# A change to a kernel

A Trainium2 kernel in Tile. Each change is traced through the code before it is run; then its result is given, and at the end why.

## The inputs

The reference program's inputs, by name, type and shape:

~~~text
L0_attn_hidden_states: float32 [4, 256, 512]
L0_attn_Wq: float32 [4096, 512]
L0_attn_bq: float32 [4096]
L0_attn_Wk: float32 [1024, 512]
L0_attn_bk: float32 [1024]
L0_attn_Wv: float32 [1024, 512]
L0_attn_bv: float32 [1024]
L0_attn_Wo: float32 [512, 4096]
L0_attn_M: float32 [8, 128, 128]
L0_attn_z: float32 [8, 128]
L0_ffn_W_base: float32 [512, 512]
L0_ffn_b_base: float32 [512]
L0_ffn_W_router: float32 [8, 512]
L0_ffn_A: float32 [8, 16, 512]
L0_ffn_B: float32 [8, 512, 16]
L1_attn_in_proj_w: float32 [18560, 512]
L1_attn_conv_w: float32 [10240, 1, 4]
L1_attn_conv_b: float32 [10240]
L1_attn_dt_bias: float32 [128]
L1_attn_A_log: float32 [128]
L1_attn_D: float32 [128]
L1_attn_norm_w: float32 [8192]
L1_attn_out_proj_w: float32 [512, 8192]
L1_ffn_W_up: float32 [512, 512]
L1_ffn_gate_w: float32 [4, 512]
L1_ffn_expert_bias: float32 [4]
L1_ffn_lora_A: float32 [4, 8, 512]
L1_ffn_lora_B: float32 [4, 512, 8]
~~~

## The kernel

This version passes the check below. Parts that the changes do not touch are left out, as marked.

~~~python
from collections import deque
from contextlib import ExitStack, nullcontext
import concourse.bass as bass
import concourse.tile as tile
from concourse import mybir
from concourse.masks import make_identity, make_lower_triangular, make_upper_triangular
from concourse._compat import with_exitstack
F32 = mybir.dt.float32
AF = mybir.ActivationFunctionType
ALU = mybir.AluOpType
AX = mybir.AxisListType
P = 128
NTOK = 1024
DM = 512
KT = DM // P
NT = NTOK // P
NKV = 8
NG = 4
NB = 4
SEQ = 256
NPAIR = 64
NGRP = 8
PPG = NPAIR // NGRP
INTER = 8192
TAPS = 4
T_GATE, T_X, T_B, T_C, T_DT = 0, 64, 128, 136, 144
@with_exitstack
def model_kernel(ctx: ExitStack, tc: tile.TileContext, a: dict, out: bass.AP):
    nc = tc.nc
    const = ctx.enter_context(tc.tile_pool(name="const", bufs=1))
    small = ctx.enter_context(tc.tile_pool(name="small", bufs=NT))
    winp = ctx.enter_context(tc.tile_pool(name="winp", bufs=2))
    woutp = ctx.enter_context(tc.tile_pool(name="woutp", bufs=6))
    dram = ctx.enter_context(tc.tile_pool(name="dram", bufs=1, space=bass.MemoryType.DRAM))
    x = []
    x_d = dram.tile([NTOK, DM], F32, tag="x_d", name="x_d")
    xnT = const.tile([P, KT, NTOK], F32, tag="xnT", name="xnT")
    ident = const.tile([P, P], F32, tag="ident", name="ident")
    make_identity(nc, ident)
    tri_le = const.tile([P, P], F32, tag="tri_le", name="tri_le")
    make_upper_triangular(nc, tri_le)
    tri_gt = const.tile([P, P], F32, tag="tri_gt", name="tri_gt")
    make_lower_triangular(nc, tri_gt, diag=False)
    ones = const.tile([P, 1], F32, tag="ones", name="ones")
    nc.vector.memset(ones, 1.0)
    eps = const.tile([P, 1], F32, tag="eps", name="eps")
    nc.vector.memset(eps, 1e-5)
    rank = const.tile([P, 8], F32, tag="rank", name="rank")
    for e in range(8):
        nc.vector.memset(rank[:, e : e + 1], float(8 - e))
    def toks(t):
        return slice(t * P, (t + 1) * P)
    def flat(ps):
        return ps.rearrange("p a b -> p (a b)")
    def chunks(ap):
        return ap.rearrange("p (b c l) -> p b c l", c=2, l=P)
    def mm_features(ps, w, nfeat=KT):
        for n in range(2):
            for k in range(nfeat):
                nc.tensor.matmul(
                    ps[:, n, :],
                    lhsT=w[:, k, :],
                    rhs=xnT[:, k, n * 512 : (n + 1) * 512],
                    start=(k == 0),
                    stop=(k == nfeat - 1),
                )
    def layernorm(t, psum, xnp, on_act=False):
        st = small.tile([P, 6], F32, tag="ln_st", name=f"ln_st{t}")
        nc.vector.bn_stats(st, x[t])
        mv = small.tile([P, 2], F32, tag="ln_mv", name=f"ln_mv{t}")
        nc.vector.bn_aggr(mv, st)
        sd = small.tile([P, 1], F32, tag="ln_sd", name=f"ln_sd{t}")
        nc.scalar.activation(sd, mv[:, 1:2], AF.Sqrt, bias=eps, scale=1.0)
        rs = small.tile([P, 1], F32, tag="ln_rs", name=f"ln_rs{t}")
        nc.vector.reciprocal(rs, sd)
        xn = xnp.tile([P, DM], F32, tag="xn", name=f"xn{t}")
        if on_act:
            sh = small.tile([P, 1], F32, tag="ln_sh", name=f"ln_sh{t}")
            nc.vector.tensor_scalar(sh, mv[:, 0:1], rs, -1.0, ALU.mult, ALU.mult)
            nc.scalar.activation(xn, x[t], AF.Identity, bias=sh, scale=rs)
        else:
            nc.vector.tensor_scalar(xn, x[t], mv[:, 0:1], rs, ALU.subtract, ALU.mult)
        ps = psum.tile([P, 512], F32, tag="mm1", name=f"ln_ps{t}")
        for k in range(KT):
            nc.tensor.transpose(ps[:, toks(k)], xn[:, toks(k)], ident)
        nc.scalar.copy(xnT[:, :, toks(t)], ps.rearrange("p (k t) -> p k t", k=KT))
    def bcast(ap, shape):
        return ap.unsqueeze(len(shape) - 1).to_broadcast(shape)
    def bcast_mid(ap, shape):
        return ap.unsqueeze(1).to_broadcast(shape)
    def first_max(pool, v, E, name):
        sh = [P, NT, E]
        mx = pool.tile([P, NT], F32, tag="fm_mx", name=f"{name}_mx")
        nc.vector.tensor_reduce(mx, v, AX.X, ALU.max)
        sc = pool.tile(sh, F32, tag="fm_sc", name=f"{name}_sc")
        nc.vector.tensor_tensor(sc, v, bcast(mx, sh), ALU.is_equal)
        nc.vector.tensor_tensor(sc, sc, bcast_mid(rank[:, :E], sh), ALU.mult)
        ms = pool.tile([P, NT], F32, tag="fm_ms", name=f"{name}_ms")
        nc.vector.tensor_reduce(ms, sc, AX.X, ALU.max)
        oh = pool.tile(sh, F32, tag="fm_oh", name=f"{name}_oh")
        nc.vector.tensor_tensor(oh, sc, bcast(ms, sh), ALU.is_equal)
        return mx, oh
    def lora_mixture(name, E, R, w_base, w_cat, w_up, route, psum, pool, done, ready=None):
        ER = E * R
        lg = pool.tile([P, NT, E], F32, tag="lg", name=f"{name}_lg")
        h = pool.tile([P, NT, P], F32, tag="e", name=f"{name}_h")
        if ER < P:
            nc.gpsimd.memset(h, 0.0)
        for t in range(NT):
            if ready:
                ready(t)
            ps = psum.tile([P, 512], F32, tag="mm1", name=f"{name}_psl{t}")
# ... lines 113 to 122 left out
        hT = pool.tile([P, NTOK], F32, tag="sig", name=f"{name}_hT")
        def base(t):
            ps = psum.tile([P, 512], F32, tag="mm1", name=f"{name}_pso{t}")
            for k in range(KT):
                nc.tensor.matmul(
                    ps,
                    lhsT=xnT[:, k, toks(t)],
                    rhs=w_base[k // 2][:, k % 2, :] if isinstance(w_base, list) else w_base[:, k, :],
                    start=(k == 0),
                    stop=False,
                )
            return ps
        ahead = 3
        held = {t: base(t) for t in range(ahead)}
# ... lines 137 to 139 left out
        ps = psum.tile([P, 2, 512], F32, tag="mm2", name=f"{name}_psT")
# ... lines 141 to 149 left out
    with ExitStack() as c0:
        cw = c0.enter_context(tc.tile_pool(name="w0", bufs=1))
        wqp = c0.enter_context(tc.tile_pool(name="wq0", bufs=3))
        stg = c0.enter_context(tc.tile_pool(name="stg0", bufs=2))
        act = c0.enter_context(tc.tile_pool(name="act0", bufs=2))
        xp = c0.enter_context(tc.tile_pool(name="x0", bufs=1))
        xns = c0.enter_context(tc.tile_pool(name="xn0", bufs=4))
        psum = c0.enter_context(tc.tile_pool(name="ps0", bufs=2, space=bass.MemoryType.PSUM))
        psum1 = c0.enter_context(tc.tile_pool(name="ps01", bufs=4, space=bass.MemoryType.PSUM))
        class Both:
            @staticmethod
            def tile(shape, dt, tag, name):
                return (psum if tag == "mm2" else psum1).tile(shape, dt, tag=tag, name=name)
        for t in range(NT):
            x.append(xp.tile([P, DM], F32, tag=f"x{t}", name=f"x{t}"))
            (nc.scalar if t % 2 else nc.sync).dma_start(out=x[t], in_=a["x"][toks(t), :])
        def load_wq(h):
            w = wqp.tile([P, KT, P], F32, tag="wq", name=f"wq{h}")
            nc.sync.dma_start(out=w, in_=a["wq"][h])
            return w
        wq = {h: load_wq(h) for h in range(3)}
        bq = cw.tile([P, NKV], F32, tag="bq", name="bq")
        nc.sync.dma_start(out=bq, in_=a["bq"])
        mem = cw.tile([P, NKV, P + 1], F32, tag="mem", name="mem")
        nc.sync.dma_start(out=mem, in_=a["M"])
        wo = cw.tile([P, NKV, DM], F32, tag="wo", name="wo")
        for h in range(NKV):
            s = stg.tile([P, NG, DM], F32, tag="wo_s", name=f"wo_s{h}")
            if h < 2:
                nc.gpsimd.tensor_copy(s[:, 0, 0:1], x[NT - 1][:, 0:1])
            nc.gpsimd.dma_start(out=s, in_=a["wo"][h])
            nc.gpsimd.tensor_tensor(wo[:, h, :], s[:, 0, :], s[:, 1, :], ALU.add)
            nc.gpsimd.tensor_tensor(wo[:, h, :], wo[:, h, :], s[:, 2, :], ALU.add)
            nc.gpsimd.tensor_tensor(wo[:, h, :], wo[:, h, :], s[:, 3, :], ALU.add)
        f0_base = cw.tile([P, KT, DM], F32, tag="f0_base", name="f0_base")
        f0_cat = cw.tile([P, KT, 136], F32, tag="f0_cat", name="f0_cat")
        f0_up = cw.tile([P, DM], F32, tag="f0_up", name="f0_up")
        f0_bias = cw.tile([P, DM], F32, tag="f0_bias", name="f0_bias")
        nc.gpsimd.dma_start(out=f0_cat, in_=a["f0_cat"])
        nc.gpsimd.dma_start(out=f0_base, in_=a["f0_base"])
        nc.gpsimd.dma_start(out=f0_up, in_=a["f0_up"])
        nc.gpsimd.dma_start(out=f0_bias, in_=a["f0_bias"].to_broadcast([P, DM]))
        for t in range(NT):
            layernorm(t, Both, xns, on_act=t % 3 != 0)
        ret = [cw.tile([P, NTOK], F32, tag=f"ret{h}", name=f"ret{h}") for h in range(NKV)]
        sig, rtok = {}, {}
        def queries(h):
            w = wq.pop(h)
            ps = Both.tile([P, 2, 512], F32, "mm2", f"ps_q{h}")
            mm_features(ps, w)
            if h + 3 < NKV:
                wq[h + 3] = load_wq(h + 3)
            e = act.tile([P, NTOK], F32, tag="e", name=f"e{h}")
            nc.vector.tensor_scalar(e, flat(ps), bq[:, h : h + 1], 0.0, ALU.add, ALU.min)
            s = act.tile([P, NTOK], F32, tag="sig", name=f"sig{h}")
# ... lines 205 to 208 left out
        def retrieve(h):
            s = sig.pop(h)
            r = act.tile([P, NT, P], F32, tag="rtok", name=f"rtok{h}")
            for t0 in range(0, NT, 3):
                n = min(3, NT - t0)
                ps = Both.tile([P, 512], F32, "mm1", f"ps_n{h}_{t0}")
# ... lines 215 to 219 left out
                rd = small.tile([P, 3], F32, tag="rd", name=f"rd{h}_{t0}")[:, :n]
# ... lines 221 to 224 left out
        def turn(h):
            r = rtok.pop(h)
            for half in range(2):
                ps = Both.tile([P, 512], F32, "mm1", f"ps_t{h}_{half}")
                for i in range(4):
                    nc.tensor.transpose(ps[:, toks(i)], r[:, half * 4 + i, :], ident)
                nc.scalar.copy(ret[h][:, half * 512 : (half + 1) * 512], ps)
# ... lines 232 to 238 left out
        for t in range(NT):
            ps = Both.tile([P, 512], F32, "mm1", f"ps_o{t}")
# ... lines 241 to 250 left out
        def route_top2(lg):
            E = 8
            sh = [P, NT, E]
            mx = act.tile([P, NT], F32, tag="r_mx", name="r_mx")
            nc.vector.tensor_reduce(mx, lg, AX.X, ALU.max)
            p = act.tile(sh, F32, tag="r_p", name="r_p")
            nc.vector.tensor_tensor(p, lg, bcast(mx, sh), ALU.subtract)
            nc.scalar.activation(p, p, AF.Exp)
            sm = act.tile([P, NT], F32, tag="r_sm", name="r_sm")
# ... lines 260 to 263 left out
            rest = act.tile(sh, F32, tag="r_rest", name="r_rest")
            nc.vector.scalar_tensor_tensor(rest, oh1, -2.0, p, ALU.mult, ALU.add)
            p2, oh2 = first_max(act, rest, E, "top2")
            tot = act.tile([P, NT], F32, tag="r_tot", name="r_tot")
# ... lines 268 to 270 left out
            cmb = act.tile(sh, F32, tag="r_cmb", name="r_cmb")
            nc.vector.tensor_tensor(cmb, oh1, oh2, ALU.add)
            nc.vector.tensor_tensor(cmb, cmb, p, ALU.mult)
            nc.vector.tensor_tensor(cmb, cmb, bcast(tot, sh), ALU.mult)
            return cmb
        def then_norm(t):
            nc.sync.dma_start(out=x_d[toks(t), :], in_=x[t])
            if t >= 1:
                layernorm(t - 1, Both, act)
        lora_mixture("f0", 8, 16, f0_base, f0_cat, f0_up, route_top2, Both, act, then_norm)
        layernorm(NT - 1, Both, act)
    with ExitStack() as c1:
        cw = c1.enter_context(tc.tile_pool(name="w1", bufs=1))
        psum2 = c1.enter_context(tc.tile_pool(name="ps1", bufs=1, space=bass.MemoryType.PSUM))
        psum1 = c1.enter_context(tc.tile_pool(name="ps11", bufs=2, space=bass.MemoryType.PSUM))
        psumi = c1.enter_context(tc.tile_pool(name="ps1i", bufs=4, space=bass.MemoryType.PSUM))
        class Psum:
            @staticmethod
            def tile(shape, dt, tag, name):
                return {"mm2": psum2, "mm1": psum1, "in": psumi}[tag].tile(shape, dt, tag=tag, name=name)
        last = {"pe": None, "one": None, "two": None, "adt": None, "bar": None}
        def issue_after(ins):
            return tc.issue_after(ins.ins) if ins else nullcontext()
        convw = cw.tile([P, 80, TAPS], F32, tag="convw", name="convw")
        nc.sync.dma_start(out=convw, in_=a["convw"])
        convb = cw.tile([P, 80], F32, tag="convb", name="convb")
        nc.sync.dma_start(out=convb, in_=a["convb"])
        normw = cw.tile([P, NPAIR], F32, tag="normw", name="normw")
        nc.sync.dma_start(out=normw, in_=a["normw"])
        dd = cw.tile([P, NPAIR], F32, tag="dd", name="dd")
        nc.sync.dma_start(out=dd, in_=a["D"])
        f1_cat = cw.tile([P, KT, 36], F32, tag="f1_cat", name="f1_cat")
        nc.sync.dma_start(out=f1_cat, in_=a["f1_cat"])
        f1_bias = cw.tile([P, 4], F32, tag="f1_bias", name="f1_bias")
        nc.sync.dma_start(out=f1_bias, in_=a["f1_bias"].to_broadcast([P, 4]))
        ssq = cw.tile([P, NTOK], F32, tag="ssq", name="ssq")
        nc.gpsimd.memset(ssq, 0.0)
        dt = cw.tile([P, NT, P], F32, tag="dt", name="dt")
        cs = cw.tile([P, NT, P], F32, tag="cs", name="cs")
        dtr = cw.tile([P, NB, P], F32, tag="dtr", name="dtr")
        prod_d = [
            [dram.tile([2, P, 512], F32, tag=f"prod{m}{q}", name=f"prod_d{m}{q}") for q in range(4)]
            for m in range(2)
        ]
        cs_d = dram.tile([P, (NT + NB) * P], F32, tag="cs_d", name="cs_d")
        bcp = c1.enter_context(tc.tile_pool(name="bcp", bufs=1))
        b2 = c1.enter_context(tc.tile_pool(name="b2", bufs=2))
        wsp = c1.enter_context(tc.tile_pool(name="wsp", bufs=2))
        snp = c1.enter_context(tc.tile_pool(name="snp", bufs=1))
        b3 = c1.enter_context(tc.tile_pool(name="b3", bufs=3))
        fin = c1.enter_context(tc.tile_pool(name="fin", bufs=1))
        xyp = c1.enter_context(tc.tile_pool(name="xyp", bufs=9))
        osp = c1.enter_context(tc.tile_pool(name="osp", bufs=3))
        def time_steps():
            wdt = b3.tile([P, KT, P], F32, tag="sg", name="wdt")
            nc.sync.dma_start(out=wdt, in_=a["win"][T_DT])
            per_head = woutp.tile([P, 2, P], F32, tag="wout", name="per_head")
            dtb, na = per_head[:, 0], per_head[:, 1]
            nc.sync.dma_start(out=dtb, in_=a["dt_bias"].to_broadcast([P, P]))
            nc.sync.dma_start(out=na, in_=a["A_log"].to_broadcast([P, P]))
            nc.scalar.activation(na, na, AF.Exp)
            ps = Psum.tile([P, 2, 512], F32, "mm2", "ps_dt")
            for t in range(NT):
                for k in range(KT):
                    last["pe"] = nc.tensor.matmul(
                        flat(ps)[:, toks(t)],
                        lhsT=xnT[:, k, toks(t)],
                        rhs=wdt[:, k, :],
                        start=(k == 0),
                        stop=(k == KT - 1),
                    )
            sh = [P, NT, P]
            uv = b2.tile([P, 2, NT, P], F32, tag="cst", name="dt_uv")
            v, u = uv[:, 0], uv[:, 1]
            nc.vector.tensor_tensor(
                v, flat(ps).rearrange("p (t h) -> p t h", h=P), bcast_mid(dtb, sh), ALU.add
            )
            nc.scalar.activation(u, v, AF.Abs)
            nc.scalar.activation(u, u, AF.Exp, scale=-1.0)
            rs = b2.tile([P, 2, NT, P], F32, tag="cst", name="dt_rs")
            r, s2 = rs[:, 0], rs[:, 1]
            nc.vector.tensor_scalar(r, u, 2.0, None, ALU.add)
            nc.vector.reciprocal(r, r)
            yield
            nc.vector.tensor_tensor(u, u, r, ALU.mult)
            nc.vector.tensor_tensor(s2, u, u, ALU.mult)
            nc.vector.tensor_scalar(r, s2, 1.0 / 15, None, ALU.mult)
            for n in (13, 11, 9, 7, 5, 3):
                if n == 7:
                    yield
                nc.vector.scalar_tensor_tensor(r, r, 1.0 / n, s2, ALU.add, ALU.mult)
            nc.vector.scalar_tensor_tensor(r, r, 1.0, u, ALU.add, ALU.mult)
            nc.vector.tensor_scalar(v, v, 0.0, None, ALU.max)
            nc.vector.scalar_tensor_tensor(dt, r, 2.0, v, ALU.mult, ALU.add)
            adt = b2.tile(sh, F32, tag="xdt", name="adt")
            nc.vector.tensor_scalar(na, na, -1.0, None, ALU.mult)
            last["adt"] = nc.vector.tensor_tensor(adt, dt, bcast_mid(na, sh), ALU.mult)
            yield adt
        def sums(adt):
            ps = Psum.tile([P, 2, 512], F32, "mm2", "ps_cs")
# ... lines 371 to 379 left out
            pr = Psum.tile([P, 512], F32, "mm1", "ps_rev")
# ... lines 381 to 391 left out
        def spread_sums(_):
            ps = Psum.tile([P, 2, 512], F32, "mm2", "ps_csT")
            for t in range(NT):
                last["pe"] = nc.tensor.transpose(flat(ps)[:, toks(t)], cs[:, t, :], ident)
            csT = b2.tile([P, NTOK], F32, tag="xdt", name="csT")
            nc.scalar.activation(csT, flat(ps), AF.Identity, scale=-1.0)
            nc.sync.dma_start(out=cs_d[:, :NTOK], in_=csT)
            nc.sync.dma_start(
                out=cs_d[:, NTOK:].rearrange("h (b l) -> h b l", l=P), in_=chunks(csT)[:, :, 1, :]
            )
        def quarter(k, n):
            return xnT[:, 2 * k : 2 * k + 2, n * 512 : (n + 1) * 512]
        tok = [bcp.tile([P, 2, 512], F32, tag=f"tok{i}", name=f"tok{i}") for i in range(3)]
        tok.insert(2, quarter(0, 1))
        def token_sums():
            sub = lambda o, p, q: nc.vector.tensor_tensor(o, p, q, ALU.subtract)
            sub(tok[0], quarter(0, 1), quarter(0, 0))
            sub(tok[1], quarter(1, 1), tok[0])
            sub(tok[2], quarter(1, 1), quarter(0, 1))
            sub(tok[3], quarter(1, 0), tok[1])
        def weight_sums(n):
            w = weights[n]
            v = wsp.tile([P, 4, 2, P], F32, tag="wsum", name=f"wsum{n}")
            op = nc.gpsimd.tensor_tensor
            op(v[:, 0], w[:, 1, 0:2], w[:, 1, 2:4], ALU.add)
            op(v[:, 1], v[:, 0], w[:, 0, 0:2], ALU.subtract)
            op(v[:, 2], w[:, 0, 0:2], w[:, 1, 0:2], ALU.subtract)
            op(v[:, 3], w[:, 0, 2:4], v[:, 1], ALU.subtract)
            wsums[n] = v
        def project(n, one, two):
            w, v = weights.pop(n), wsums.pop(n)
            def product(ps, wt, tk, start=False):
                with issue_after(last["bar"]):
                    for k in range(2):
                        last["pe"] = nc.tensor.matmul(
                            ps,
                            lhsT=wt[:, k, :],
                            rhs=tk[:, k, :],
                            start=start and k == 0,
                            stop=k == 1,
                            skip_group_check=not start,
                        )
            def keep(ps, i):
                c = snp.tile([P, 512], F32, tag=f"keep{i}", name=f"keep{n}_{i}")
                nc.scalar.copy(c, ps)
                return c
            pd = Psum.tile([P, 512], F32, "in", f"pd{n}")
            product(pd, v[:, 0], tok[0], True)
            c3 = keep(pd, 0)
            pa = Psum.tile([P, 512], F32, "in", f"pa{n}")
            product(pa, w[:, 0, 0:2], quarter(0, 0), True)
            c1 = keep(pa, 1)
            yield
            pb = Psum.tile([P, 512], F32, "in", f"pb{n}")
            product(pb, w[:, 0, 2:4], quarter(1, 0), True)
            nc.vector.tensor_tensor(one[:, 0:512], pb, c1, ALU.add)
            product(pa, v[:, 1], tok[1])
            c2 = keep(pa, 2)
            product(pd, v[:, 3], quarter(1, 1))
            last["one"] = nc.vector.tensor_tensor(one[:, 512:], pd, c2, ALU.add)
            yield
            product(pa, v[:, 2], tok[2])
            last["two"] = nc.vector.tensor_tensor(two[:, 512:], pa, c3, ALU.add)
            yield
            product(pa, w[:, 1, 2:4], tok[3])
            return pa
        def conv_silu(raw, i, dst):
            src = raw.rearrange("p (b t) -> p b t", t=SEQ)
            d = dst.rearrange("p (b t) -> p b t", t=SEQ)
# ... lines 461 to 473 left out
        def load_win(i0, i1, name):
            w = winp.tile([P, 2, KT, P], F32, tag="win", name=name)
            nc.sync.dma_start(out=w[:, 0], in_=a["win"][i0])
            nc.sync.dma_start(out=w[:, 1], in_=a["win"][i1])
            return w
        units = []
# ... lines 480 to 482 left out
        weights, wsums, held = {}, {}, {}
        group = {}
        def prefetch(n):
            if n < len(units):
                kind, i = units[n]
                t0, t1 = (T_B + i, T_C + i) if kind == "bc" else (T_X + i, T_GATE + i)
                weights[n] = load_win(t0, t1, f"win{n}")
                weight_sums(n)
        delayed = {0: [], 1: []}
        def later(n, step):
            if n in delayed:
                delayed[n].append(step)
            else:
                step()
        def stage_a(n):
            kind, i = units[n]
            raw = b2.tile([P, NTOK], F32, tag="raw", name=f"raw{n}")
            first = xyp.tile([P, NTOK], F32, tag="xy", name=f"xT{n}")
            second = b3.tile([P, NTOK], F32, tag="sg", name=f"sg{n}")
            if kind == "bc":
                raw2 = xyp.tile([P, NTOK], F32, tag="xy", name=f"raw2_{n}")
                pa = yield from project(n, raw, raw2)
                nc.scalar.copy(raw2[:, :512], pa)
                later(n, lambda: conv_silu(raw, 64 + i, first))
                later(n, lambda: conv_silu(raw2, 72 + i, second))
                held[n] = [first, second]
            else:
                pa = yield from project(n, raw, second)
                later(n, lambda: conv_silu(raw, i, first))
                nc.scalar.activation(second[:, :512], pa, AF.Silu)
                nc.scalar.activation(second[:, 512:], second[:, 512:], AF.Silu)
                held[n] = {"xT": first, "sg": second}
            prefetch(n + 2)
            yield
        def load_sums(n):
            kind, j = units[n]
            if kind == "bc":
                return
            cst = b2.tile([P, 2, NT + NB, P], F32, tag="cst", name=f"cst{j}")
            nc.sync.dma_start(
                out=cst.rearrange("p h c l -> p h (c l)"),
                in_=cs_d[2 * j : 2 * j + 2, :].unsqueeze(0).to_broadcast([P, 2, (NT + NB) * P]),
            )
            held[n].update(cst=cst)
        def stage_t(n):
            kind, i = units[n]
            if kind == "bc":
                bt, ct = held.pop(n)
                ps = Psum.tile([P, 2, 512], F32, "mm2", f"ps_g0{i}")
                p1 = Psum.tile([P, 512], F32, "mm1", f"ps_g1{i}")
# ... lines 533 to 547 left out
                gt = bcp.tile([P, NT + NB, P], F32, tag="gt", name=f"gt{i}")
# ... lines 549 to 565 left out
            ps = Psum.tile([P, 2, 512], F32, "mm2", f"ps_xt{j}")
            for t in range(NT):
                last["pe"] = nc.tensor.transpose(flat(ps)[:, toks(t)], hd["xT"][:, toks(t)], ident)
            xdt = b2.tile([P, NT, P], F32, tag="xdt", name=f"xdt{j}")
# ... lines 570 to 576 left out
            xdr = b2.tile([P, NB, P], F32, tag="xdr", name=f"xdr{j}")
            nc.vector.tensor_tensor(
                xdr.rearrange("p b (h e) -> p b h e", e=64),
                flat(ps).rearrange("p (b c h e) -> p b c h e", c=2, h=2, e=64)[:, :, 0],
                bcast(dtr[:, :, 2 * j : 2 * j + 2], [P, NB, 2, 64]),
                ALU.mult,
            )
            m = hd["cst"]
            for hh in range(2):
                h = 2 * j + hh
                for c in range(NT):
                    nc.scalar.activation(
                        m[:, hh, c, :], m[:, hh, c, :], AF.Relu, bias=cs[:, c, h : h + 1], scale=1.0
                    )
            mf = m.rearrange("p h c l -> p h (c l)")
            nc.scalar.activation(mf, mf, AF.Exp, scale=-1.0)
            for hh in range(2):
                nc.vector.tensor_tensor(mf[:, hh], mf[:, hh], gr.rearrange("p c l -> p (c l)"), ALU.mult)
            hd["xdt"], hd["xdr"] = xdt, xdr
        ys = []
        def stage_c(n):
            if not 0 <= n < len(units) or units[n][0] == "bc":
                return
            j, hd = units[n][1], held.pop(n)
            xdt, xdr, m = hd["xdt"], hd["xdr"], hd["cst"]
            py = Psum.tile([P, 2, 512], F32, "mm2", f"ps_y{j}")
            for c in range(NT):
                halves = [slice(hh * 64, (hh + 1) * 64) for hh in range(2)]
                for hh, e in enumerate(halves):
                    last["pe"] = nc.tensor.matmul(
                        flat(py)[e, toks(c)],
                        lhsT=xdt[:, c, e],
                        rhs=m[:, hh, c, :],
                        start=True,
                        stop=c % 2 == 0,
                    )
                for hh, e in enumerate(halves if c % 2 else []):
                    last["pe"] = nc.tensor.matmul(
                        flat(py)[e, toks(c)],
                        lhsT=xdr[:, c // 2, e],
                        rhs=m[:, hh, NT + c // 2, :],
                        start=False,
                        stop=True,
                    )
            y = hd["xT"]
            nc.vector.scalar_tensor_tensor(y, y, dd[:, j : j + 1], flat(py), ALU.mult, ALU.add)
            sq = xdt.rearrange("p c l -> p (c l)")
            nc.scalar.activation(sq, y, AF.Square)
            nc.vector.scalar_tensor_tensor(
                y, y, normw[:, j : j + 1], hd["sg"], ALU.mult, ALU.mult
            )
            nc.vector.tensor_tensor(ssq, ssq, sq, ALU.add)
            ys.append(y)
        wouts = {}
        def load_wout(j):
            if j < NPAIR:
                w = woutp.tile([P, DM], F32, tag="wout", name=f"wout{j}")
                nc.sync.dma_start(out=w, in_=a["wout"][j])
                wouts[j] = w
        osums, ysums = {}, {}
        def out_weight_sums(i):
            if 2 * i + 2 < NPAIR:
                e, o = wouts[2 * i], wouts[2 * i + 1]
                v = osp.tile([P, 3, 256], F32, tag="osum", name=f"osum{i}")
                op = nc.gpsimd.tensor_tensor
                op(v[:, 0], e[:, 256:], o[:, 256:], ALU.add)
                op(v[:, 1], v[:, 0], e[:, :256], ALU.subtract)
                op(v[:, 2], o[:, :256], v[:, 1], ALU.subtract)
                op(e[:, 256:], e[:, :256], e[:, 256:], ALU.subtract)
                osums[i] = v
        def out_token_sums(i):
            e, o = ys[2 * i], ys[2 * i + 1]
            t = [b2.tile([P, 512], F32, tag=f"ysum{k}", name=f"ysum{i}_{k}") for k in range(3)]
            sub = lambda r, p, q: nc.vector.tensor_tensor(r, p, q, ALU.subtract)
            sub(t[0], e[:, 512:], e[:, :512])
            sub(t[1], o[:, 512:], t[0])
            sub(t[2], t[1], o[:, :512])
            sub(e[:, 512:], o[:, 512:], e[:, 512:])
            ysums[i] = t
        def out_operands(i, m, p):
            e, o, v, t = wouts[2 * i], wouts[2 * i + 1], osums[i], ysums[i]
            ye, yo = ys[2 * i], ys[2 * i + 1]
            lo, hi = slice(m * P, (m + 1) * P), slice(256 + m * P, 256 + (m + 1) * P)
            return [
                (e[:, lo], ye[:, :512]),
                (o[:, lo], yo[:, :512]),
                (v[:, 2, lo], yo[:, 512:]),
                (o[:, hi], t[2]),
                (v[:, 0, lo], t[0]),
                (v[:, 1, lo], t[1]),
                (e[:, hi], ye[:, 512:]),
            ][p]
        def out_product(m, p, over, bank, to):
            ps = Psum.tile([P, 512], F32, bank, f"ps_p{over[-1]}_{m}_{p}")
            for i in over:
                w, y = out_operands(i, m, p)
                last["pe"] = nc.tensor.matmul(ps, lhsT=w, rhs=y, start=i == over[0], stop=i == over[-1])
            to(ps, m, p, over)
        def add_up(ps, m, p, over):
            st = osp.tile([P, 512], F32, tag="prod", name=f"prod{over[-1]}_{m}_{p}")
            nc.scalar.copy(st, ps)
            first = over[0] == 0
            nc.gpsimd.dma_start(
                out=prod_d[m][p // 2][p % 2], in_=st, accum_op=ALU.bypass if first else ALU.add
            )
        prods = []
        def load_prods():
            homes = [bcp.tile([P, 2, 512], F32, tag=f"tok{q}", name=f"out_a{q}") for q in range(3)]
            homes += [wsp.tile([P, 2, 512], F32, tag="wsum", name=f"out_b{q}") for q in range(2)]
            homes += [b2.tile([P, 2, 512], F32, tag="raw", name=f"out_c{q}") for q in range(2)]
            rest = homes[6]
            for m in range(2):
                tiles = homes[3 * m : 3 * m + 3]
                for q in range(3):
                    nc.sync.dma_start(out=tiles[q], in_=prod_d[m][q].rearrange("c p t -> p c t"))
                nc.sync.dma_start(out=rest[:, m], in_=prod_d[m][3][0])
                prods.append([tiles[p // 2][:, p % 2] for p in range(6)] + [rest[:, m]])
        def add_last(ps, m, p, over):
            nc.vector.tensor_tensor(prods[m][p], ps, prods[m][p], ALU.add)
        def put_together(m):
            g = prods[m]
            op = nc.vector.tensor_tensor
            op(g[1], g[0], g[1], ALU.add)
            op(g[5], g[0], g[5], ALU.add)
            op(g[6], g[5], g[6], ALU.add)
            op(g[3], g[6], g[3], ALU.subtract)
            op(g[6], g[6], g[4], ALU.add)
            op(g[5], g[5], g[4], ALU.add)
            op(g[2], g[5], g[2], ALU.add)
            return [[g[1], g[2]], [g[3], g[6]]]
        ORDER = (0, 1, 2, 4, 5, 6, 3)
        todo = deque()
        def begin_out(i):
            out_token_sums(i)
            for p in ORDER:
                todo.append((i % 2, p, (i - 1, i) if i else (0,)))
        def out_products(n, bank, to):
            for _ in range(min(n, len(todo))):
                m, p, over = todo.popleft()
                out_product(m, p, over, bank, to)
        def end_out(i):
            if i:
                load_wout(2 * i + 4)
                load_wout(2 * i + 5)
                out_weight_sums(i + 2)
        prefetch(0)
        prefetch(1)
        steps = time_steps()
        next(steps)
        token_sums()
        for j in range(6):
            load_wout(j)
        for i in range(3):
            out_weight_sums(i)
        adt = []
        def more_steps(_):
            with issue_after(last["two"]):
                adt.append(next(steps))
        def convolve(tile):
            n, behind_this = tile
            with issue_after(last[behind_this]):
                delayed[n].pop(0)()
        def first_sums(_):
            sums(adt[-1])
        early = {
            0: ([], [], [(more_steps, 0)]),
            1: ([], [], [(more_steps, 0), (convolve, (0, "adt"))]),
            2: ([], [(first_sums, 0), (convolve, (0, "one"))], [(convolve, (1, "two")), (spread_sums, 0), (load_sums, 1)]),
            3: ([], [(stage_t, 0), (stage_t, 1)], []),
            4: ([(stage_t, 2)], [(stage_c, 1)], [(stage_c, 2), (stage_t, 3)]),
        }
        def turn(n, i):
            if n not in early:
                step, m = [(None, 0), (stage_c, n - 2), (stage_t, n - 1)][i]
                if step and 0 <= m < len(units):
                    step(m)
            elif early[n][i]:
                with issue_after(last["pe"]):
                    for step, m in early[n][i]:
                        step(m)
                last["bar"] = last["pe"]
        began = 0
        for n in range(len(units) + 2):
            a_steps = stage_a(n) if n < len(units) else iter(())
            bank, to = ("mm1", add_up) if n < len(units) else ("in", add_last)
            if n == len(units):
                load_prods()
            if len(ys) >= 2 * began + 2:
                begin_out(began)
                began += 1
            share = len(todo) // 2 if len(todo) > 4 and n < len(units) else len(todo)
            next(a_steps, None)
            out_products(2, bank, to)
            turn(n, 0)
            next(a_steps, None)
            turn(n, 1)
            next(a_steps, None)
            out_products(share - 2, bank, to)
            if share and not todo:
                end_out(began - 1)
            turn(n, 2)
            next(a_steps, None)
            if n == max(early):
                last["bar"] = None
            if 1 < n < len(units):
                load_sums(n)
            if n == len(units):
                for p in ORDER:
                    out_product(1, p, (NPAIR // 2 - 2,), bank, to)
        class Fin:
            @staticmethod
            def tile(shape, dt, tag, name):
                if tag in ("e", "sig"):
                    return b2.tile(shape, dt, tag={"e": "xdt", "sig": "raw"}[tag], name=name)
                if tag == "xn":
                    return woutp.tile(shape, dt, tag="wout", name=name)
                return fin.tile(shape, dt, tag=tag, name=name)
        class PsumF:
            @staticmethod
            def tile(shape, dt, tag, name):
                return Psum.tile(shape, dt, {"mm2": "mm2", "mm1": "in"}[tag], name)
        f1_base = [winp.tile([P, 2, DM], F32, tag="win", name=f"f1_base{k}") for k in range(2)]
        for k in range(2):
            nc.sync.dma_start(out=f1_base[k], in_=a["f1_base"][:, 2 * k : 2 * k + 2, :])
        f1_up = b3.tile([P, DM], F32, tag="sg", name="f1_up")
        nc.gpsimd.memset(f1_up, 0.0)
        nc.sync.dma_start(out=f1_up[:32, :], in_=a["f1_up"])
        x_v = x_d.rearrange("(t p) d -> p t d", p=P)
        xr = []
        for q in range(2):
            xr.append(b2.tile([P, 4, DM], F32, tag="cst", name=f"xr{q}"))
            nc.sync.dma_start(out=xr[q], in_=x_v[:, 4 * q : 4 * q + 4, :])
        pv = Psum.tile([P, 512], F32, "mm1", "ps_var")
        for t in range(NT):
            nc.tensor.matmul(pv[:, t : t + 1], lhsT=ssq[:, toks(t)], rhs=ones, start=True, stop=True)
        rs = small.tile([P, NT], F32, tag="rms", name="rms")
        nc.scalar.activation(rs, pv[:, :NT], AF.Sqrt, bias=eps, scale=1.0 / INTER)
        nc.vector.reciprocal(rs, rs)
        parts = [put_together(m) for m in range(2)]
        def finish(t):
            ps = Psum.tile([P, 512], F32, "mm1", f"ps_out{t}")
            for j in (NPAIR - 2, NPAIR - 1):
                nc.tensor.matmul(
                    ps, lhsT=ys[j][:, toks(t)], rhs=wouts[j], start=j == NPAIR - 2, stop=j == NPAIR - 1
                )
            for d in range(4):
                part = parts[d % 2][d // 2][t // 4]
                nc.tensor.matmul(
                    ps[:, toks(d)], lhsT=part[:, toks(t % 4)], rhs=ident, start=False, stop=True,
                    skip_group_check=True,
                )
            x[t] = xr[t // 4][:, t % 4, :]
            nc.vector.scalar_tensor_tensor(x[t], ps, rs[:, t : t + 1], x[t], ALU.mult, ALU.add)
            layernorm(t, PsumF, Fin, on_act=True)
        def ready(i):
            for t in range(3) if i == 0 else range(i + 2, min(i + 3, NT)):
                finish(t)
        def route_top1(lg):
            nc.vector.tensor_tensor(lg, lg, bcast_mid(f1_bias, [P, NT, 4]), ALU.add)
            return first_max(Fin, lg, 4, "f1")[1]
        def store(t):
            nc.sync.dma_start(out=out[toks(t), :], in_=x[t])
        lora_mixture("f1", 4, 8, f1_base, f1_cat, f1_up, route_top1, PsumF, Fin, store, ready)
def kernel(**inputs):
# ... lines 841 to 844 left out
    def stationary(w, n):
        return w.reshape(n, P, KT, P).transpose(0, 3, 2, 1)
    def moving(w):
        return w.T.reshape(KT, P, w.shape[0]).transpose(1, 0, 2)
    def columns(v):
        return v.reshape(-1, P).T
# ... lines 851 to 876 left out
    for name, v in laid.items():
        v = np.ascontiguousarray(v)
        arrays[f"in_{name}"] = v
        args[name] = nc.dram_tensor(f"in_{name}", v.shape, mybir.dt.from_np(v.dtype), kind="ExternalInput").ap()
    out = nc.dram_tensor("out", (NTOK, DM), F32, kind="ExternalOutput").ap()
# ... lines 882 to 886 left out
~~~

## The check

Each version is built for the chip and then run in the instruction-level simulator with its race detector on. The run must end, and the outputs must be finite and agree with the reference within bounds. A version can fail by a data race, a semaphore race, a deadlock, NaN or inf, wrong values, a read of memory that it has not written, or a refusal by the build. The simulator fills memory that was never written with NaN and refuses most reads of bytes that still belong to an earlier tile. Tile gives a tile its slot at its first write; tiles of one tag take their slots in the order in which the code first writes them, while other ready work may be reordered; a deadlock over slots is found when the kernel is built.

## Change 1, to the kernel above

~~~diff
--- before.py
+++ after.py
@@ -48,6 +48,7 @@
     rank = const.tile([P, 8], F32, tag="rank", name="rank")
     for e in range(8):
         nc.vector.memset(rank[:, e : e + 1], float(8 - e))
+    marks = {}
     def toks(t):
         return slice(t * P, (t + 1) * P)
     def flat(ps):
@@ -83,7 +84,7 @@
         ps = psum.tile([P, 512], F32, tag="mm1", name=f"ln_ps{t}")
         for k in range(KT):
             nc.tensor.transpose(ps[:, toks(k)], xn[:, toks(k)], ident)
-        nc.scalar.copy(xnT[:, :, toks(t)], ps.rearrange("p (k t) -> p k t", k=KT))
+        marks["xnT"] = nc.scalar.copy(xnT[:, :, toks(t)], ps.rearrange("p (k t) -> p k t", k=KT))
     def bcast(ap, shape):
         return ap.unsqueeze(len(shape) - 1).to_broadcast(shape)
     def bcast_mid(ap, shape):
@@ -180,7 +181,7 @@
             nc.gpsimd.dma_start(out=s, in_=a["wo"][h])
             nc.gpsimd.tensor_tensor(wo[:, h, :], s[:, 0, :], s[:, 1, :], ALU.add)
             nc.gpsimd.tensor_tensor(wo[:, h, :], wo[:, h, :], s[:, 2, :], ALU.add)
-            nc.gpsimd.tensor_tensor(wo[:, h, :], wo[:, h, :], s[:, 3, :], ALU.add)
+            marks["wo"] = nc.gpsimd.tensor_tensor(wo[:, h, :], wo[:, h, :], s[:, 3, :], ALU.add)
         f0_base = cw.tile([P, KT, DM], F32, tag="f0_base", name="f0_base")
         f0_cat = cw.tile([P, KT, 136], F32, tag="f0_cat", name="f0_cat")
         f0_up = cw.tile([P, DM], F32, tag="f0_up", name="f0_up")
@@ -288,7 +289,7 @@
             @staticmethod
             def tile(shape, dt, tag, name):
                 return {"mm2": psum2, "mm1": psum1, "in": psumi}[tag].tile(shape, dt, tag=tag, name=name)
-        last = {"pe": None, "one": None, "two": None, "adt": None, "bar": None}
+        last = {"pe": None, "one": None, "two": None, "adt": None, "bar": None, "keep": None}
         def issue_after(ins):
             return tc.issue_after(ins.ins) if ins else nullcontext()
         convw = cw.tile([P, 80, TAPS], F32, tag="convw", name="convw")
@@ -328,7 +329,8 @@
             dtb, na = per_head[:, 0], per_head[:, 1]
             nc.sync.dma_start(out=dtb, in_=a["dt_bias"].to_broadcast([P, P]))
             nc.sync.dma_start(out=na, in_=a["A_log"].to_broadcast([P, P]))
-            nc.scalar.activation(na, na, AF.Exp)
+            with issue_after(marks["xnT"]):
+                nc.scalar.activation(na, na, AF.Exp)
             ps = Psum.tile([P, 2, 512], F32, "mm2", "ps_dt")
             for t in range(NT):
                 for k in range(KT):
@@ -433,7 +435,7 @@
                         )
             def keep(ps, i):
                 c = snp.tile([P, 512], F32, tag=f"keep{i}", name=f"keep{n}_{i}")
-                nc.scalar.copy(c, ps)
+                last["keep"] = nc.scalar.copy(c, ps)
                 return c
             pd = Psum.tile([P, 512], F32, "in", f"pd{n}")
             product(pd, v[:, 0], tok[0], True)
@@ -593,7 +595,7 @@
             for hh in range(2):
                 nc.vector.tensor_tensor(mf[:, hh], mf[:, hh], gr.rearrange("p c l -> p (c l)"), ALU.mult)
             hd["xdt"], hd["xdr"] = xdt, xdr
-        ys = []
+        ys, outputs = [], {}
         def stage_c(n):
             if not 0 <= n < len(units) or units[n][0] == "bc":
                 return
@@ -622,10 +624,14 @@
             nc.vector.scalar_tensor_tensor(y, y, dd[:, j : j + 1], flat(py), ALU.mult, ALU.add)
             sq = xdt.rearrange("p c l -> p (c l)")
             nc.scalar.activation(sq, y, AF.Square)
-            nc.vector.scalar_tensor_tensor(
-                y, y, normw[:, j : j + 1], hd["sg"], ALU.mult, ALU.mult
-            )
-            nc.vector.tensor_tensor(ssq, ssq, sq, ALU.add)
+            outputs[n] = y, sq, hd["sg"]
+        def stage_d(n):
+            if n not in outputs:
+                return
+            j, (y, sq, sg) = units[n][1], outputs.pop(n)
+            with issue_after(last["two"]):
+                nc.vector.scalar_tensor_tensor(y, y, normw[:, j : j + 1], sg, ALU.mult, ALU.mult)
+                nc.vector.tensor_tensor(ssq, ssq, sq, ALU.add)
             ys.append(y)
         wouts = {}
         def load_wout(j):
@@ -633,9 +639,10 @@
                 w = woutp.tile([P, DM], F32, tag="wout", name=f"wout{j}")
                 nc.sync.dma_start(out=w, in_=a["wout"][j])
                 wouts[j] = w
+        SEVEN = NPAIR // 2 - 2
         osums, ysums = {}, {}
         def out_weight_sums(i):
-            if 2 * i + 2 < NPAIR:
+            if i < SEVEN:
                 e, o = wouts[2 * i], wouts[2 * i + 1]
                 v = osp.tile([P, 3, 256], F32, tag="osum", name=f"osum{i}")
                 op = nc.gpsimd.tensor_tensor
@@ -666,36 +673,35 @@
                 (v[:, 1, lo], t[1]),
                 (e[:, hi], ye[:, 512:]),
             ][p]
-        def out_product(m, p, over, bank, to):
-            ps = Psum.tile([P, 512], F32, bank, f"ps_p{over[-1]}_{m}_{p}")
+        def out_product(m, p, over):
+            ps = Psum.tile([P, 512], F32, "mm1", f"ps_p{over[-1]}_{m}_{p}")
             for i in over:
                 w, y = out_operands(i, m, p)
                 last["pe"] = nc.tensor.matmul(ps, lhsT=w, rhs=y, start=i == over[0], stop=i == over[-1])
-            to(ps, m, p, over)
-        def add_up(ps, m, p, over):
-            st = osp.tile([P, 512], F32, tag="prod", name=f"prod{over[-1]}_{m}_{p}")
-            nc.scalar.copy(st, ps)
-            first = over[0] == 0
-            nc.gpsimd.dma_start(
-                out=prod_d[m][p // 2][p % 2], in_=st, accum_op=ALU.bypass if first else ALU.add
-            )
-        prods = []
-        def load_prods():
-            homes = [bcp.tile([P, 2, 512], F32, tag=f"tok{q}", name=f"out_a{q}") for q in range(3)]
-            homes += [wsp.tile([P, 2, 512], F32, tag="wsum", name=f"out_b{q}") for q in range(2)]
-            homes += [b2.tile([P, 2, 512], F32, tag="raw", name=f"out_c{q}") for q in range(2)]
-            rest = homes[6]
-            for m in range(2):
-                tiles = homes[3 * m : 3 * m + 3]
-                for q in range(3):
-                    nc.sync.dma_start(out=tiles[q], in_=prod_d[m][q].rearrange("c p t -> p c t"))
-                nc.sync.dma_start(out=rest[:, m], in_=prod_d[m][3][0])
-                prods.append([tiles[p // 2][:, p % 2] for p in range(6)] + [rest[:, m]])
-        def add_last(ps, m, p, over):
-            nc.vector.tensor_tensor(prods[m][p], ps, prods[m][p], ALU.add)
+            taken.append((ps, m, p, over))
+        taken = []
+        def add_up():
+            for ps, m, p, over in taken:
+                st = osp.tile([P, 512], F32, tag="prod", name=f"prod{over[-1]}_{m}_{p}")
+                nc.scalar.copy(st, ps)
+                nc.gpsimd.dma_start(
+                    out=prod_d[m][p // 2][p % 2], in_=st, accum_op=ALU.add if over[0] else ALU.bypass
+                )
+            taken.clear()
+        prods = {}
+        def load_prods(m):
+            tile = lambda pool, tag, q: pool.tile([P, 2, 512], F32, tag=tag, name=f"out{m}{q}")
+            if m:
+                homes = [tile(bcp, f"tok{q}", q) for q in range(3)] + [tile(b2, "raw", 3)]
+            else:
+                homes = [tile(wsp, "wsum", q) for q in range(2)] + [tile(b2, "raw", 2), tile(b3, "sg", 3)]
+            for q in range(3):
+                nc.sync.dma_start(out=homes[q], in_=prod_d[m][q].rearrange("c p t -> p c t"))
+            nc.sync.dma_start(out=homes[3][:, 0], in_=prod_d[m][3][0])
+            prods[m] = [homes[p // 2][:, p % 2] for p in range(7)]
         def put_together(m):
             g = prods[m]
-            op = nc.vector.tensor_tensor
+            op = (nc.gpsimd if m else nc.vector).tensor_tensor
             op(g[1], g[0], g[1], ALU.add)
             op(g[5], g[0], g[5], ALU.add)
             op(g[6], g[5], g[6], ALU.add)
@@ -710,10 +716,9 @@
             out_token_sums(i)
             for p in ORDER:
                 todo.append((i % 2, p, (i - 1, i) if i else (0,)))
-        def out_products(n, bank, to):
+        def out_products(n):
             for _ in range(min(n, len(todo))):
-                m, p, over = todo.popleft()
-                out_product(m, p, over, bank, to)
+                out_product(*todo.popleft())
         def end_out(i):
             if i:
                 load_wout(2 * i + 4)
@@ -723,11 +728,13 @@
         prefetch(1)
         steps = time_steps()
         next(steps)
+        last["bar"] = last["pe"]
         token_sums()
         for j in range(6):
             load_wout(j)
-        for i in range(3):
-            out_weight_sums(i)
+        with issue_after(marks["wo"]):
+            for i in range(3):
+                out_weight_sums(i)
         adt = []
         def more_steps(_):
             with issue_after(last["two"]):
@@ -743,35 +750,37 @@
             1: ([], [], [(more_steps, 0), (convolve, (0, "adt"))]),
             2: ([], [(first_sums, 0), (convolve, (0, "one"))], [(convolve, (1, "two")), (spread_sums, 0), (load_sums, 1)]),
             3: ([], [(stage_t, 0), (stage_t, 1)], []),
-            4: ([(stage_t, 2)], [(stage_c, 1)], [(stage_c, 2), (stage_t, 3)]),
+            4: ([(stage_t, 2)], [(stage_c, 1), (stage_d, 1)], [(stage_c, 2), (stage_d, 2), (stage_t, 3)]),
+            5: ([], [(stage_c, 3)], [(stage_d, 3), (stage_t, 4)]),
+            6: ([], [(stage_c, 4)], [(stage_d, 4), (stage_t, 5)]),
         }
         def turn(n, i):
             if n not in early:
-                step, m = [(None, 0), (stage_c, n - 2), (stage_t, n - 1)][i]
-                if step and 0 <= m < len(units):
-                    step(m)
+                for step, m in [(), ((stage_c, n - 2),), ((stage_d, n - 2), (stage_t, n - 1))][i]:
+                    if 0 <= m < len(units):
+                        step(m)
             elif early[n][i]:
                 with issue_after(last["pe"]):
                     for step, m in early[n][i]:
                         step(m)
                 last["bar"] = last["pe"]
         began = 0
-        for n in range(len(units) + 2):
-            a_steps = stage_a(n) if n < len(units) else iter(())
-            bank, to = ("mm1", add_up) if n < len(units) else ("in", add_last)
-            if n == len(units):
-                load_prods()
-            if len(ys) >= 2 * began + 2:
+        for n in range(len(units)):
+            a_steps = stage_a(n)
+            if began < SEVEN and len(ys) >= 2 * began + 2:
                 begin_out(began)
                 began += 1
-            share = len(todo) // 2 if len(todo) > 4 and n < len(units) else len(todo)
-            next(a_steps, None)
-            out_products(2, bank, to)
+            share = len(todo) // 2 if len(todo) > 4 else len(todo)
+            next(a_steps)
+            out_products(2)
             turn(n, 0)
-            next(a_steps, None)
+            next(a_steps)
+            with issue_after(last["keep"]):
+                add_up()
             turn(n, 1)
-            next(a_steps, None)
-            out_products(share - 2, bank, to)
+            next(a_steps)
+            out_products(share - 2)
+            add_up()
             if share and not todo:
                 end_out(began - 1)
             turn(n, 2)
@@ -780,9 +789,17 @@
                 last["bar"] = None
             if 1 < n < len(units):
                 load_sums(n)
-            if n == len(units):
-                for p in ORDER:
-                    out_product(1, p, (NPAIR // 2 - 2,), bank, to)
+        last["two"] = None
+        load_prods(1)
+        for p in ORDER:
+            out_product(0, p, (SEVEN - 1,))
+            add_up()
+        N = len(units)
+        with issue_after(last["pe"]):
+            stage_c(N - 2)
+            stage_d(N - 2)
+            stage_t(N - 1)
+        load_prods(0)
         class Fin:
             @staticmethod
             def tile(shape, dt, tag, name):
@@ -806,19 +823,40 @@
         for q in range(2):
             xr.append(b2.tile([P, 4, DM], F32, tag="cst", name=f"xr{q}"))
             nc.sync.dma_start(out=xr[q], in_=x_v[:, 4 * q : 4 * q + 4, :])
-        pv = Psum.tile([P, 512], F32, "mm1", "ps_var")
-        for t in range(NT):
-            nc.tensor.matmul(pv[:, t : t + 1], lhsT=ssq[:, toks(t)], rhs=ones, start=True, stop=True)
+        outs = {}
+        def out_project(t, j, bank="mm1"):
+            if j == NPAIR - 4:
+                outs[t] = Psum.tile([P, 512], F32, bank, f"ps_out{t}")
+            last["pe"] = nc.tensor.matmul(
+                outs[t], lhsT=ys[j][:, toks(t)], rhs=wouts[j], start=j == NPAIR - 4, stop=j == NPAIR - 1
+            )
+        parts = {1: put_together(1)}
+        AHEAD = 4
+        with issue_after(last["pe"]):
+            for t in range(AHEAD):
+                for j in (NPAIR - 4, NPAIR - 3):
+                    out_project(t, j, "mm1" if t < 2 else "in")
+        with issue_after(last["pe"]):
+            stage_c(N - 1)
+            stage_d(N - 1)
+        with issue_after(last["pe"]):
+            for t in range(AHEAD):
+                out_project(t, NPAIR - 2)
+        pv = Psum.tile([P, 2, 512], F32, "mm2", "ps_var")
+        with issue_after(last["pe"]):
+            for t in range(NT):
+                last["pe"] = nc.tensor.matmul(
+                    pv[:, 0, t : t + 1], lhsT=ssq[:, toks(t)], rhs=ones, start=True, stop=True
+                )
         rs = small.tile([P, NT], F32, tag="rms", name="rms")
-        nc.scalar.activation(rs, pv[:, :NT], AF.Sqrt, bias=eps, scale=1.0 / INTER)
+        nc.scalar.activation(rs, pv[:, 0, :NT], AF.Sqrt, bias=eps, scale=1.0 / INTER)
         nc.vector.reciprocal(rs, rs)
-        parts = [put_together(m) for m in range(2)]
+        parts[0] = put_together(0)
         def finish(t):
-            ps = Psum.tile([P, 512], F32, "mm1", f"ps_out{t}")
-            for j in (NPAIR - 2, NPAIR - 1):
-                nc.tensor.matmul(
-                    ps, lhsT=ys[j][:, toks(t)], rhs=wouts[j], start=j == NPAIR - 2, stop=j == NPAIR - 1
-                )
+            for j in [NPAIR - 1] if t < AHEAD else range(NPAIR - 4, NPAIR):
+                with issue_after(last["pe"]):
+                    out_project(t, j)
+            ps = outs.pop(t)
             for d in range(4):
                 part = parts[d % 2][d // 2][t // 4]
                 nc.tensor.matmul(
~~~

### Trace

1. Hunks in order.
   - `marks` keeps two instructions: the last `xnT` copy (ACT) and the last `wo` add (Pool). Edges now run from the Exp of `na` and from the first `out_weight_sums`.
   - `last["keep"]` is new.
   - `stage_c` is split: `stage_d` scales `y`, adds to `ssq` and appends to `ys`.
   - `SEVEN` = 30 cuts the seven-product scheme to 30 blocks (0..29).
   - `out_product` always uses `mm1` and queues into `taken`; `add_up` drains it.
   - `load_prods(m)` reuses tags `tok*`, `wsum`, `raw`, `sg`. `put_together(1)` moves to Pool.
   - `early` gains 5 and 6, the loop ends at `len(units)`, and the last two pairs run in a tail.
   - `out_project` covers pairs 60..63. `ps_out0..3` open early (two in `mm1`, two in `in`), and `pv` moves to `mm2`.

2. Marks. Can either edge close a cycle? The `xnT` mark is read in `time_steps` after scope c0, when it holds the copy from `layernorm(NT - 1, Both, act)`; that copy needs nothing from `na`. The `wo` mark is the h = 7 add, traced long before `out_weight_sums`, and it reads only `stg` data. Both keys exist before use. `last["bar"] = last["pe"]` after `next(steps)` points at the last `ps_dt` matmul, which depends on no product. All edges point backwards.

3. Unit numbering. The lines that fill `units` are left out. `early` treats 0 as "bc" (two convolutions) and 1 onward as pairs; with 8 pairs per group the printed constants fit 72 units, pair p at p + p//8 + 1. Then 71 is pair 63, 70 is pair 62 and 69 is pair 61.

4. The schedule of `begin_out`. `ys` has 2 entries after n = 4, so block 0 begins at n = 5: share 7//2 = 3, then 4 at n = 6, when todo is empty. Pair 3 is unit 4, done at n = 6, so block 1 begins at n = 7. Block 29 needs pair 59, unit 67, done at n = 69; it begins at n = 70 with share 3 and finishes at n = 71 with share 4. `end_out(29)` then loads wouts 62 and 63. Block 30 is stopped by `began < SEVEN`. On that numbering `ys` holds 62 entries after the loop.

5. Coverage of sums. m = 0 receives (0), (1,2), …, (27,28); m = 1 receives (0,1), …, (28,29). Only block 29 in m = 0 is missing, and the tail adds it with `out_product(0, p, (SEVEN - 1,))`. `ALU.add if over[0] else ALU.bypass` gives bypass only for (0,) and (0,1). The reads in `load_prods(1)` follow every m = 1 accumulate, and `load_prods(0)` is traced after the tail's. Pool accumulates against sync reads touch the same DRAM tile, so Tile orders them; the Trainium skill's DMA page says that a queue alone would not. All seven entries are loaded: p = 6 lands in `homes[3][:, 0]`.

6. Weights left raw. `if i < SEVEN` skips blocks 30 and 31, so wouts 60..63 stay untouched for `out_project`. `finish` for t ≥ 4 runs 60..63 and for t < 4 only 63, with 60, 61 and 62 already accumulated. Each output gets four pairs exactly once. Start is at 60 and stop at 63.

7. `mm1` has two slots. Can `taken` hold both while something else wants one? `out_products(2)` fills two; `turn(n, 0)` is empty except at n = 4, where no products exist. `add_up()` precedes `turn(n, 1)`. The second batch is 1 or 2 and is drained before `turn(n, 2)`, where a bc `stage_t` takes `p1`. The first drain's edge to `last["keep"]` waits for c2, which needs only `in` banks and PE products. No ring there.

8. `sg`, three slots, now held until `stage_d`. At n, `sg{n}` of a pair is first written by the `two` add in the third segment. It needs `sg{n-3}`, released by `stage_d(n-3)` in turn(n-1, 2). At n = 4 `sg4` needs `sg1`: `stage_d(1)` sits in turn(4, 1), where `last["two"]` is still unit 3's, so its edge does not point at the write waiting for it. From n = 5 on, `stage_d(n-2)` follows two(n) while `sg` n-2, n-1 and n fill the three slots. It fits.

9. `xdt`, two slots, `sq` now living until `stage_d`. In turn(n, 2) `stage_d(n-2)` precedes `stage_t(n-1)`. At n = 4: xdt0 and xdt1 are live, both are finished, then xdt2. The tail orders `stage_d(N - 2)` before `stage_t(N - 1)`. The Square reads `y` before the in-place scale; that WAR is tracked.

10. `cst`, two slots, in the tail. `xr0` takes cst62's slot after `stage_c(N - 2)`. `xr1` needs cst63's, whose last readers, in `stage_c(N - 1)`, are traced later. Is this a deadlock? Those matmuls need xdt63, xdr63, `m`, an `mm2` bank and earlier out_projects; none reads `xr1`, and no later sync DMA feeds them. The transfer waits and other ready work goes ahead.

11. Reused homes. `tok*` and `wsum` readers end with unit 71's products. `raw` has two slots: `out13` and `out02` follow raw70 and raw71, both consumed by convolutions in the fourth `next`. `out03` takes a `sg` slot beside sg70 and sg71; `f1_up` then gets sg70's after `stage_d(N - 2)`. `hT` waits for a `raw` home, whose readers end with `finish(7)`. All are [P, 1024] fp32 footprints. Pool's `put_together(1)` touches SBUF only, so the ban on PSUM is kept.

12. `wout`, six slots. After `end_out(29)` 58..63 are live; 58 and 59 free after the tail products, so `xn` tiles circulate through two slots. Even an `xn` that waited for 60 would not block: out_project 4..7 needs `mm1` banks freed by the DVE add in `finish`, never an `xn`.

13. Tail PSUM. `ps_out0` and `ps_out1` take both `mm1` banks after the tail products are drained; `ps_out2` and `ps_out3` take two of four `in` banks. `ln_ps`, `psl` and later the three held bases use the others, and `finish(2)`/`finish(3)` release theirs. `ps_out4` onward reuse `mm1`. `stage_c(N - 1)` and `pv` follow one another in `mm2`. The Trainium skill's PSUM page says that a starting matmul clears the whole bank's bits in the quadrants it writes: the open `ps_out` groups sit in different banks, and `pv` holds only one-matmul columns. `parts` accumulate after the group's stop, in the bank that group wrote.

14. Names. `ys[62]` is appended by `stage_d(N - 2)` before `out_project(t, NPAIR - 2)`; `ys[63]` comes before `finish`. `last["two"] = None` gives a nullcontext. `parts` has keys 1 and 0 before `finish`.

15. Weighing. No fault is found. The riskiest access is the `xr[1]` load waiting on cst63, closed by `stage_c(N - 1)` having no input from it. The next is the held `mm1` pairs, closed by `add_up()` before the turns. The remaining doubt is the unit order in the unseen lines and scheduler slot behaviour. The forecast is a pass.

Verdict before the run: it passes the check (chance of passing: 80 in 100).

### Result

The version passed the check. It also gave the right result on a Trainium2 chip.

## Why change 1 passed

A near version deadlocked:

~~~text
DeadlockException: Deadlock detected!
Tile wout6_2346 (needed by I-2347, InstDMACopy from kernel.py::640) is waiting for a slot of tag 'wout' of pool 'woutp' (bufs=6); all of that tag's slots are held by wout0_1416, wout1_1418, wout2_1420, wout3_1422, wout4_1424, wout5_1426.
Tile win6_1870 (needed by I-1871, InstDMACopy from kernel.py::478) is waiting for a slot of tag 'win' of pool 'winp' (bufs=2); all of that tag's slots are held by win4_1610, win5_1702.
Tile sg4_1714 (needed by I-1797, InstTensorTensor from kernel.py::456) is waiting for a slot of tag 'sg' of pool 'b3' (bufs=3); all of that tag's slots are held by sg1_1490, sg2_1543, sg3_1622.
[cut]
~~~

From that version to this one:

~~~diff
--- before.py
+++ after.py
@@ -751,5 +751,5 @@
             2: ([], [(first_sums, 0), (convolve, (0, "one"))], [(convolve, (1, "two")), (spread_sums, 0), (load_sums, 1)]),
             3: ([], [(stage_t, 0), (stage_t, 1)], []),
-            4: ([(stage_t, 2)], [(stage_c, 1)], [(stage_d, 1), (stage_c, 2), (stage_d, 2), (stage_t, 3)]),
+            4: ([(stage_t, 2)], [(stage_c, 1), (stage_d, 1)], [(stage_c, 2), (stage_d, 2), (stage_t, 3)]),
             5: ([], [(stage_c, 3)], [(stage_d, 3), (stage_t, 4)]),
             6: ([], [(stage_c, 4)], [(stage_d, 4), (stage_t, 5)]),
~~~

The tightest place is unit 4 and tag `sg`, which has three slots (`b3`, `bufs=3`). By message, sg1, sg2 and sg3 hold them all. For a pair, `second` is first written by the add stored as `last["two"]`, so sg4 needs sg1 released. The last reader of sg1 now sits in `stage_d(1)`, under `with issue_after(last["two"])`, which queues those DVE instructions behind whichever add `last["two"]` names at that moment.

This version calls `(stage_d, 1)` in turn(4, 1), before the third `next(a_steps)`. `last["two"]` is still unit 3's add, and sg1 is released without unit 4's own `last["two"]` add. From n = 5 the order `stage_d(n-2)` after two(n) fits: sg{n} needs only sg{n-3}, released a trip earlier.

The near version called `(stage_d, 1)` in turn(4, 2). The edge then pointed at unit 4's own add: that add waits for sg1, and sg1's last reader waits for that add. The message reports "sg4_1714 (needed by I-1797, InstTensorTensor ...)". It does not name the reader that fails to release sg1; likely it is `stage_d(1)`'s `scalar_tensor_tensor`. The win6 and wout6 waits are likely consequences.

The deciding rule, from code and message: an instruction that frees a slot must not be queued behind the write that needs that slot. The kernel before had that reader in `stage_c`, with no such edge.

The trace in hindsight. The forecast was right. Step 8 decided it: it names sg1, the three slots and that the edge "does not point at the write waiting for it". The near run confirms this.

False words: step 2 says the `wo` add "reads only `stg` data", but it also reads `wo[:, h, :]`. Step 7 says c2 "needs only `in` banks and PE products"; it also needs the one `keep2` slot, freed by the previous unit's `last["one"]` add. Step 11 says readers of a `raw` home "end with finish(7)"; that holds for out13, while out02 holds p = 4 and 5, last read in `put_together(0)`.

Step 3 guessed the unit order from left-out lines, and step 4 rests on it. The pass settles the `xr1` and `mm1` doubts for this build.

To carry over. When a change moves a tile's last reader behind an ordering edge to a "latest instruction" variable, check at each call which instruction the variable names, and whether that instruction's first write waits for the slot this reader frees, the hand-scheduled early trips included.
